# A change to a kernel

A Trainium2 kernel in Tile. Each change is traced through the code before it is run; then its result is given, and at the end why.

## The inputs

From the reference program:

~~~python
kernel_name = 'mk_gnn_preln_d1_gnn_r8_c1a144'
def setup_inputs(seed: int=0):
    np.random.seed(seed)
    _w = jnp.asarray
    def _rec_inputs():
        import jax
        import jax.numpy as jnp
        _gk = jax.random.key(seed)
        x = -0.0005121 + 1.001 * jax.random.normal(jax.random.fold_in(_gk, 1), (12500, 64), jnp.float32)
        _s = jax.random.randint(jax.random.fold_in(_gk, 2), (200000,), 0, 12500, jnp.int32)
        _d = jax.random.randint(jax.random.fold_in(_gk, 3), (200000,), 0, 12500, jnp.int32)
        _loop = jnp.arange(12500, dtype=jnp.int32)
        src = jnp.concatenate([_s, _d, _loop])
        dst = jnp.concatenate([_d, _s, _loop])
        _o = jnp.argsort(dst, stable=True)
        src = src[_o]
        dst = dst[_o]
        edge_attr_32 = -9.77346e-05 + 0.999888 * jax.random.normal(jax.random.fold_in(_gk, 12), (412500, 32), jnp.float32)
        return (x, src, dst, edge_attr_32)
    x, src, dst, edge_attr_32 = _rec_inputs()
    def _L0_gnn_setup():
        import jax, jax.numpy as jnp
        import numpy as np
        N_NODES = 6250
        N_EDGES = 200000
        NODE_DIM = 64
        EDGE_DIM = 32
        UNITS = 64
        def _glorot(key, shape):
            fan_in, fan_out = (shape[0], shape[1])
            lim = jnp.sqrt(6.0 / (fan_in + fan_out))
            return jax.random.uniform(key, shape, jnp.float32, -lim, lim)
        key = jax.random.key(seed)
        ks = jax.random.split(key, 16)
        msg_in = 2 * NODE_DIM + EDGE_DIM
        upd_in = NODE_DIM + UNITS
        return {'node_features': jax.random.normal(ks[0], (N_NODES, NODE_DIM), jnp.float32), 'edge_features': jax.random.normal(ks[1], (N_EDGES, EDGE_DIM), jnp.float32), 'senders': jax.random.randint(ks[2], (N_EDGES,), 0, N_NODES, jnp.int32), 'receivers': jnp.sort(jax.random.randint(ks[3], (N_EDGES,), 0, N_NODES, jnp.int32)), 'W1': _glorot(ks[4], (msg_in, UNITS)), 'b1': jnp.zeros((UNITS,), jnp.float32), 'W2': _glorot(ks[5], (UNITS, UNITS)), 'b2': jnp.zeros((UNITS,), jnp.float32), 'Wa1': _glorot(ks[6], (msg_in, UNITS)), 'ba1': jnp.zeros((UNITS,), jnp.float32), 'Wa2': _glorot(ks[7], (UNITS, 1)), 'ba2': jnp.zeros((1,), jnp.float32), 'Wu1': _glorot(ks[8], (upd_in, UNITS)), 'bu1': jnp.zeros((UNITS,), jnp.float32), 'Wu2': _glorot(ks[9], (UNITS, UNITS)), 'bu2': jnp.zeros((UNITS,), jnp.float32)}
    _L0_gnn_all = _L0_gnn_setup()
    _L0_gnn_in = {k: v for k, v in _L0_gnn_all.items() if k in ('W1', 'b1', 'W2', 'b2', 'Wa1', 'ba1', 'Wa2', 'ba2', 'Wu1', 'bu1', 'Wu2', 'bu2')}
    del _L0_gnn_all
    return {'x': x, 'src': src, 'dst': dst, 'edge_attr_32': edge_attr_32, 'L0_gnn_W1': _L0_gnn_in['W1'], 'L0_gnn_b1': _L0_gnn_in['b1'], 'L0_gnn_W2': _L0_gnn_in['W2'], 'L0_gnn_b2': _L0_gnn_in['b2'], 'L0_gnn_Wa1': _L0_gnn_in['Wa1'], 'L0_gnn_ba1': _L0_gnn_in['ba1'], 'L0_gnn_Wa2': _L0_gnn_in['Wa2'], 'L0_gnn_ba2': _L0_gnn_in['ba2'], 'L0_gnn_Wu1': _L0_gnn_in['Wu1'], 'L0_gnn_bu1': _L0_gnn_in['bu1'], 'L0_gnn_Wu2': _L0_gnn_in['Wu2'], 'L0_gnn_bu2': _L0_gnn_in['bu2']}
~~~

## The kernel

This version passes the check below. Parts that the changes do not touch are left out, as marked.

~~~python
from contextlib import ExitStack
import concourse.bass as bass
import concourse.tile as tile
from concourse import bass_isa, mybir
from concourse._compat import with_exitstack
from concourse.masks import make_identity
F32 = mybir.dt.float32
I32 = mybir.dt.int32
AF = mybir.ActivationFunctionType
ALU = mybir.AluOpType
AX = mybir.AxisListType
ENG = mybir.EngineType
PSUM = bass.MemoryType.PSUM
DRAM = bass.MemoryType.DRAM
P = 128
D = 64
DE = 32
U = 64
C = 2 * U
S1 = U + 1
K = 8
G = 16
R = 32
SHIFT = 8
W = R + SHIFT
WR = 64
H = K // 2
E2 = H * P
B = 4
NQ = 4
TABLES = 4
EPS = 1e-5
NEG = -3.0e38
BIG = 3.0e38
WHY = "a receiver's number; windows past the last node are padded"
@with_exitstack
def gnn_kernel(ctx: ExitStack, tc: tile.TileContext, n_edges, x, src, dst, dst_row, first, edge,
               W1, b1, W2, b2, Wa1, ba1, Wa2, ba2, Wu1, bu1, Wu2, bu2, out):
    nc = tc.nc
    NB = x.shape[0] // P
    T = src.shape[1]
    NG = T // K
    NP = NB * P
    CB = 14 if NB % 14 == 0 else 1
    full = n_edges // P
    const = ctx.enter_context(tc.tile_pool(name="const", bufs=1))
    dram = ctx.enter_context(tc.tile_pool(name="dram", bufs=1, space=DRAM))
    ts_d = dram.tile([NP, C], F32, name="ts_d")
    tr_d = dram.tile([NP + WR, C], F32, name="tr_d")
    hT_d = dram.tile([D, NB, P], F32, name="hT_d")
    bu_d = dram.tile([U, NB, P], F32, name="bu_d")
    xb_d = dram.tile([NP, D], F32, name="xb_d")
    ident = const.tile([P, P], F32, name="ident")
    make_identity(nc, ident)
    w_node = const.tile([D + 1, 2 * C + U], F32, name="w_node")
    nc.vector.memset(w_node[D:D + 1, C:2 * C], 0.0)
    nc.sync.dma_start(w_node[:D, 0:U], Wa1[0:D, :])
    nc.sync.dma_start(w_node[:D, U:C], W1[0:D, :])
    nc.sync.dma_start(w_node[D:D + 1, 0:U], ba1[None, :])
    nc.sync.dma_start(w_node[D:D + 1, U:C], b1[None, :])
    nc.scalar.dma_start(w_node[:D, C:C + U], Wa1[D:2 * D, :])
    nc.scalar.dma_start(w_node[:D, C + U:2 * C], W1[D:2 * D, :])
    nc.scalar.dma_start(w_node[:D, 2 * C:], Wu1[0:D, :])
    nc.scalar.dma_start(w_node[D:D + 1, 2 * C:], bu1[None, :])
    nc.vector.tensor_scalar(w_node[:, 0:2 * C], w_node[:, 0:2 * C], 0.5, None, op0=ALU.mult)
    we = const.tile([P, C], F32, name="we")
    nc.vector.memset(we, 0.0)
    for r in (0, 64, 96):
        nc.scalar.dma_start(we[r:r + DE, 0:U], Wa1[2 * D:, :])
        nc.scalar.dma_start(we[r:r + DE, U:], W1[2 * D:, :])
    nc.vector.tensor_scalar(we, we, 0.5, None, op0=ALU.mult)
    src_sb = const.tile([P, T], I32, name="src_sb")
    base_sb = const.tile([1, NG + 1], I32, name="base_sb")
    nc.scalar.dma_start(base_sb[:, :NG], first)
    def across(ap, n, name, dtype=F32, parts=P):
        t = const.tile([parts, n], dtype, name=name)
        nc.scalar.dma_start(t, bass.AP(tensor=ap.tensor, offset=ap.offset, ap=[[0, parts], [1, n]]))
        return t
    wa2 = across(Wa2, U, "wa2")
    ba2_c = across(ba2, 1, "ba2_c")
    bu2_r = across(bu2, D, "bu2_r")
    w2b = const.tile([S1, U], F32, name="w2b")
    nc.scalar.dma_start(w2b[:U, :], W2)
    nc.scalar.dma_start(w2b[U:S1, :], b2[None, :])
    wu1a = const.tile([U, U], F32, name="wu1a")
    nc.scalar.dma_start(wu1a, Wu1[D:, :])
    wu2 = const.tile([U, D], F32, name="wu2")
    nc.scalar.dma_start(wu2, Wu2)
    iota_w = const.tile([P, 2, W], F32, name="iota_w")
    nc.gpsimd.iota(iota_w, pattern=[[-SHIFT, 2], [1, W]], base=0, channel_multiplier=0,
                   allow_small_or_imprecise_dtypes=True)
    iota_p = const.tile([P, 1], F32, name="iota_p")
# ... lines 93 to 95 left out
    real = const.tile([P, K], F32, name="real")
# ... lines 97 to 99 left out
    unreal = const.tile([P, K], F32, name="unreal")
    nc.vector.tensor_scalar(unreal, real, 1.0, BIG, op0=ALU.subtract, op1=ALU.mult)
    zero = const.tile([P, P], F32, name="zero")
    nc.vector.memset(zero, 0.0)
    nc.scalar.dma_start(tr_d[NP:, :], zero[:WR, :])
    dloc = const.tile([P, T], F32, name="dloc")
    bj = const.tile([WR, NG, 2], F32, name="bj")
    far = const.tile([P, 3], F32, name="far")
    wrong = const.tile([P, 1], I32, name="wrong")
    gather = ctx.enter_context(tc.tile_pool(name="gather", bufs=8))
    with tc.tile_pool(name="node1", bufs=1) as node1, \
            tc.tile_pool(name="node", bufs=2) as node, \
            tc.tile_pool(name="node_ps", bufs=2, space=PSUM) as node_ps:
        x_v = x.rearrange("(p b) d -> p b d", b=NB)
        xcs = []
        for c in range(0, NB, CB):
            xc = node.tile([P, CB, D], F32, name="xc", bufs=3)
# ... lines 117 to 119 left out
        dst_sb = node1.tile([P, T], I32, name="dst_sb")
        nc.sync.dma_start(dst_sb, dst)
        base_p = node1.tile([P, NG], I32, name="base_p")
        nc.sync.dma_start(base_p, bass.AP(tensor=first.tensor, offset=first.offset,
                                          ap=[[0, P], [1, NG]]))
        hT = node1.tile([D + 1, NB, P], F32, name="hT")
        nc.gpsimd.memset(hT[D:D + 1], 1.0)
        def windows():
            nc.vector.tensor_tensor(dloc.rearrange("p (g k) -> p g k", k=K),
                                    dst_sb.rearrange("p (g k) -> p g k", k=K),
                                    base_p[:, :, None].to_broadcast([P, NG, K]), ALU.subtract)
            last4 = dloc.rearrange("p (g k) -> p g k", k=K)[:, :, H:]
            nc.vector.tensor_scalar(last4, last4, -float(SHIFT), None, op0=ALU.add)
            for h in range(2):
                nc.vector.tensor_scalar(bj[:, :, h], base_p[:WR, :], iota_p[:WR], float(SHIFT * h),
                                        op0=ALU.add, op1=ALU.add)
            fall = node1.tile([P, NG - 1], F32, name="fall")
            nc.vector.tensor_tensor(fall, base_p[:, :NG - 1], base_p[:, 1:], ALU.subtract)
            nc.vector.tensor_reduce(far[:, 2:3], fall, AX.X, ALU.max)
        for c in range(0, NB, CB):
# ... lines 140 to 142 left out
            mean = node.tile([P, CB], F32, name="mean")
            nc.vector.tensor_reduce(mean, xc, AX.X, ALU.add)
            nc.vector.tensor_scalar(mean, mean, 1.0 / D, None, op0=ALU.mult)
            xm = node.tile([P, CB, D], F32, name="xm")
            nc.vector.tensor_tensor(xm, xc, mean[:, :, None].to_broadcast([P, CB, D]), ALU.subtract)
            sq = node.tile([P, CB, D], F32, name="sq")
            nc.scalar.activation(sq, xm, AF.Square)
            rstd = node.tile([P, CB], F32, name="rstd")
# ... lines 151 to 154 left out
            h = node.tile([P, CB, D], F32, name="h")
            nc.vector.scalar_tensor_tensor(h, xm, 0.0, rstd[:, :, None].to_broadcast([P, CB, D]),
                                           op0=ALU.max, op1=ALU.mult)
            ts = node.tile([P, CB, C], F32, name="ts")
            for b in range(0, CB, 4):
                n = min(4, CB - b)
                pt = node_ps.tile([D, 4, P], F32, name="pt")
                for i in range(n):
                    nc.tensor.transpose(pt[:, i, :], h[:, b + i, :], ident)
                nc.vector.tensor_copy(hT[:D, c + b:c + b + n, :], pt[:, :n, :])
                pn = node_ps.tile([P, 4, C], F32, name="pn")
                for i in range(n):
                    nc.tensor.matmul(pn[:, i, :], hT[:, c + b + i, :], w_node[:, 0:C],
                                     start=True, stop=True)
                nc.scalar.copy(ts[:, b:b + n, :], pn[:, :n, :])
            nc.sync.dma_start(ts_d.rearrange("(p b) f -> p b f", b=NB)[:, c:c + CB, :], ts)
            nc.scalar.dma_start(hT_d[:, c:c + CB, :], hT[:D, c:c + CB, :])
        for c in range(0, NB, CB):
            tr = node.tile([P, CB, C], F32, name="tr")
            for b in range(0, CB, 4):
                n = min(4, CB - b)
                pn = node_ps.tile([P, 4, C], F32, name="pn")
                for i in range(n):
                    tc.keep_in_program_order(
                        nc.tensor.matmul(pn[:, i, :], hT[:, c + b + i, :], w_node[:, C:2 * C],
                                         start=True, stop=True))
                nc.vector.tensor_copy(tr[:, b:b + n, :], pn[:, :n, :])
            nc.scalar.dma_start(tr_d[:NP, :].rearrange("(p b) f -> p b f", b=NB)[:, c:c + CB, :], tr)
    one_pass(tc, n_edges, locals())
    again = nc.values_load(wrong[0:1, 0:1], min_val=0, max_val=1,
                           skip_runtime_bounds_check_because="it is the outcome of a comparison")
    with tc.If(again > 0):
        general(tc, n_edges, locals(), dst)
def node_bias(tc, b, v, work, ps):
    nc = tc.nc
    NB, w_node = v["NB"], v["w_node"]
    n = min(4, NB - b)
    hb = work.tile([D + 1, 4, P], F32, name="hb")
    nc.vector.memset(hb[D:, :, :], 1.0)
    nc.sync.dma_start(hb[:D, :n, :], v["hT_d"][:, b:b + n, :])
    pb = ps.tile([P, 4, P], F32, name="mt")
    nc.tensor.matmul(pb[:U, :n, :], w_node[:, 2 * C:], hb[:, :n, :], start=True, stop=True)
    bu = work.tile([U, 4, P], F32, name="bu")
    nc.scalar.copy(bu[:, :n, :], pb[:U, :n, :])
    nc.sync.dma_start(v["bu_d"][:, b:b + n, :], bu[:, :n, :])
def node_rest(tc, b, v, work):
    nc = tc.nc
    NB = v["NB"]
    n = min(4, NB - b)
    xt = work.tile([P, 4, P], F32, name="hb")[:, :n, :D]
    nc.sync.dma_start(xt, v["x"].rearrange("(p b) d -> p b d", b=NB)[:, b:b + n, :])
    nc.vector.tensor_tensor(xt, xt, v["bu2_r"][:, None, :].to_broadcast([P, n, D]), ALU.add)
    nc.sync.dma_start(v["xb_d"].rearrange("(p b) d -> p b d", b=NB)[:, b:b + n, :], xt)
def one_pass(tc, n_edges, v):
    nc = tc.nc
    NB, T, NG, NP, CB = (v[k] for k in ("NB", "T", "NG", "NP", "CB"))
    ident, iota_w, bj, dloc, src_sb, base_sb, real, unreal, far, wrong = (
        v[k] for k in ("ident", "iota_w", "bj", "dloc", "src_sb", "base_sb", "real", "unreal",
                       "far", "wrong"))
    ts_d, tr_d, bu_d, edge, dst_row = (v[k] for k in ("ts_d", "tr_d", "bu_d", "edge", "dst_row"))
    wa2, ba2_c, w2b, wu1a, wu2, we, gather = (
        v[k] for k in ("wa2", "ba2_c", "w2b", "wu1a", "wu2", "we", "gather"))
    ACTS, WINS, AHEAD = 8, 3, 2
    starts = list(range(0, NG - 1, B)) + [NG - 1]
    NS = len(starts)
    batch = [sum(1 for i in starts if i <= g) - 1 for g in range(NG)]
    size = [e - i for i, e in zip(starts, starts[1:] + [NG])]
    pin = tc.keep_in_program_order
    with ExitStack() as ctx:
        keep = ctx.enter_context(tc.tile_pool(name="keep", bufs=1))
        sums = keep.tile([P, NP + W], F32, name="sums")
        nmax = keep.tile([P, NS + 1], F32, name="nmax")
        nc.vector.memset(nmax[:, 0:1], BIG)
        scale = keep.tile([P, NS], F32, name="scale")
        total = keep.tile([P, 1], F32, name="total")
        nc.vector.memset(total, 0.0)
        start = keep.tile([P, 1], F32, name="start")
        nc.vector.memset(start[0:U], 0.0)
        nc.vector.memset(start[U:], BIG)
        wu2h = keep.tile([P, 2, D], F32, name="wu2h")
        nc.vector.memset(wu2h, 0.0)
        for h in range(2):
            nc.scalar.dma_start(wu2h[h * U:(h + 1) * U, h, :], wu2)
        nc.vector.tensor_scalar(wu2h, wu2h, 0.5, None, op0=ALU.mult)
        w2u = keep.tile([S1, U], F32, name="w2u")
        acts = [keep.tile([P, K, S1], F32, name=f"acts{i}") for i in range(ACTS)]
        for a in acts:
            nc.vector.memset(a[:, :, U:S1], 1.0)
        wins = [keep.tile([P, 2, 2, C], F32, name=f"wins{i}") for i in range(WINS)]
        for w in wins:
            nc.vector.memset(w, 0.0)
            for r in range(2):
                rows = slice(WR + r * DE, WR + (r + 1) * DE)
                nc.vector.tensor_copy(w[rows, :, r, :], we[rows, None, :].to_broadcast([DE, 2, C]))
        with tc.tile_pool(name="work2", bufs=2) as work2, \
                tc.tile_pool(name="small", bufs=3) as small, \
                tc.tile_pool(name="pre_ps", bufs=AHEAD + 1, space=PSUM) as pre_ps, \
                tc.tile_pool(name="one_ps", bufs=1, space=PSUM) as one_ps:
            pes, gss, lgs, ps_, psums, sps, pps, ohs, ees, mts = ({} for _ in range(10))
            w2t_ps = one_ps.tile([P, 4, P], F32, name="mt")[:U, 0, :S1]
            nc.tensor.transpose(w2t_ps, w2b, ident[:S1, :S1])
            w2t = small.tile([U, S1], F32, name="w2t", bufs=1)
            nc.vector.tensor_copy(w2t, w2t_ps)
            w2u_ps = one_ps.tile([P, 4, P], F32, name="mt")[:S1, 0, :U]
# ... lines 259 to 261 left out
            tr_w = bass.AP(tensor=tr_d.tensor, offset=tr_d.offset,
                           ap=[[C, NP + WR - SHIFT], [SHIFT * C, 2], [1, C]])
            def registers(g, engine, at):
                n = min(NQ, NG - g)
                _, regs = nc.values_load_multi_w_load_instructions(
                    base_sb[0:1, g:g + n], engines=[engine], min_val=0, max_val=NP - 1,
                    skip_runtime_bounds_check_because=WHY)
                for i in range(n):
                    at[g + i] = regs[i]
            def load(g):
# ... lines 272 to 274 left out
                gs = gss[g] = gather.tile([P, K, C], F32, name="gs")
# ... lines 276 to 279 left out
                if g % NQ == 0:
                    n = min(NQ, NG - g) * E2
                    eo = work2.tile([P, NQ, E2], F32, name="eo")
                    db = work2.tile([WR, NQ, E2], I32, name="db")
                    for i in range(g, min(g + NQ, NG)):
                        ees[i] = eo[:, i - g, :], db[:, i - g, :]
                    nc.sync.dma_start(eo.rearrange("p g e -> p (g e)")[WR:, :n],
                                      edge[:, g * E2:g * E2 + n])
                    for r in range(2):
                        nc.sync.dma_start(
                            db.rearrange("p g e -> p (g e)")[r * R:(r + 1) * R, :n],
                            bass.AP(tensor=dst_row.tensor, offset=dst_row[r:r + 1, g * E2:].offset,
                                    ap=[[0, R], [1, n]]))
                eo, db = ees.pop(g)
                win = wins[g % WINS]
                for r in range(2):
                    nc.sync.dma_start(win[r * R:(r + 1) * R, :, r, :],
                                      tr_w[bass.ds(at_sp[g], R), :, :])
                pin(nc.vector.tensor_tensor(
                    eo[:WR, :].rearrange("p (h e) -> p h e", h=2),
                    db.rearrange("p (h e) -> p h e", h=2),
                    bj[:, g, :, None].to_broadcast([WR, 2, E2 // 2]), ALU.is_equal))
                pe = pes[g] = pre_ps.tile([P, K, C], F32, name="pe")
                for q in range(H):
                    pin(nc.tensor.matmul(pe[:, 2 * q:2 * q + 2, :], eo[:, q * P:(q + 1) * P],
                                         win[:, q // 2, :, :], start=True, stop=True))
            def begin(g):
                pin(nc.vector.tensor_tensor(gss[g], pes[g], gss[g], ALU.add))
                pin(nc.scalar.activation(pes[g], gss[g], AF.Tanh))
            def end(g):
                s = batch[g]
                if g == starts[s]:
                    lgs[s] = small.tile([P, B * K], F32, name="lg")
                gs, th = gss.pop(g), pes.pop(g)
                pin(nc.vector.scalar_tensor_tensor(acts[g % ACTS][:, :, 0:U], th[:, :, U:C], 1.0,
                                                   gs[:, :, U:C], op0=ALU.add, op1=ALU.mult))
                att = work2.tile([P, K, U], F32, name="att")
                pin(nc.vector.scalar_tensor_tensor(att, th[:, :, 0:U], 1.0, gs[:, :, 0:U],
                                                   op0=ALU.add, op1=ALU.mult))
                pin(nc.vector.tensor_tensor(att, att, wa2[:, None, :].to_broadcast([P, K, U]),
                                            ALU.mult))
                k = (g - starts[s]) * K
                pin(nc.vector.tensor_reduce(lgs[s][:, k:k + K], att, AX.X, ALU.add))
                if g == starts[s] + size[s] - 1:
                    mts[s] = top(s)
            def top(s):
                n = size[s] * K
                lg = lgs[s]
                pin(nc.vector.tensor_tensor(lg[:, :n], lg[:, :n], ba2_c.to_broadcast([P, n]), ALU.add))
                if s == NS - 1:
                    pin(nc.vector.tensor_tensor(lg[:, n - K:n], lg[:, n - K:n], real, ALU.mult))
                    pin(nc.vector.tensor_tensor(lg[:, n - K:n], lg[:, n - K:n], unreal, ALU.add))
                mx = small.tile([P, 1], F32, name="mx")
                pin(nc.vector.tensor_reduce(mx, lg[:, :n], AX.X, ALU.max))
                mt = one_ps.tile([P, 4, P], F32, name="mt")[:, 0, :]
                pin(nc.tensor.transpose(mt, mx.to_broadcast([P, P]), ident))
                return mt
            def weigh(s):
                n = size[s] * K
                gm = small.tile([P, 1], F32, name="gm")
                pin(nc.vector.tensor_reduce(gm, mts.pop(s), AX.X, ALU.max, negate=True))
                pin(nc.vector.tensor_tensor(nmax[:, s + 1:s + 2], gm, nmax[:, s:s + 1], ALU.min))
                fall = small.tile([P, 1], F32, name="fall")
                pin(nc.vector.tensor_tensor(fall, nmax[:, s + 1:s + 2], nmax[:, s:s + 1], ALU.subtract))
                pin(nc.scalar.activation(scale[:, s:s + 1], fall, AF.Exp))
                p = ps_[s] = small.tile([P, B * K], F32, name="p")
                psum = small.tile([P, 1], F32, name="psum")
                pin(nc.scalar.activation(p[:, :n], lgs.pop(s)[:, :n], AF.Exp, bias=nmax[:, s + 1:s + 2],
                                         accum_out=psum))
                psums[s] = psum
            def same(g):
                oh = ohs[g] = work2.tile([P, K, W], F32, name="oh")
                pin(nc.vector.tensor_tensor(
                    oh.rearrange("p (h k) w -> p h k w", h=2),
                    dloc[:, g * K:(g + 1) * K].rearrange("p (h k) -> p h k", h=2)[:, :, :, None]
                    .to_broadcast([P, 2, H, W]),
                    iota_w[:, :, None, :].to_broadcast([P, 2, H, W]), ALU.is_equal))
            def by_node(g):
                k = (g - starts[batch[g]]) * K
                wt = work2.tile([P, K, W], F32, name="wt")
                pin(nc.vector.tensor_tensor(
                    wt, ohs.pop(g), ps_[batch[g]][:, k:k + K, None].to_broadcast([P, K, W]), ALU.mult))
                sp = sps[g] = one_ps.tile([S1, W], F32, name="sp")
                for j in range(K):
                    pin(nc.tensor.matmul(sp, acts[g % ACTS][:, j, :], wt[:, j, :],
                                         start=j == 0, stop=j == K - 1))
            def out_of(g):
                sp = sps[g]
                ss = sps[g] = work2.tile([S1, W], F32, name="ss")
                pin(nc.scalar.copy(ss, sp))
            def project(g):
                pp = pps[g] = one_ps.tile([P, 4, P], F32, name="mt")[:U, 0, :W]
                pin(nc.tensor.matmul(pp, w2u, sps.pop(g), start=True, stop=True))
            def put(g):
                if g % NQ == 0:
                    registers(g, ENG.DVE, at_dve)
# ... lines 376 to 378 left out
                if g == starts[s]:
                    pin(nc.vector.scalar_tensor_tensor(here, here, scale[:U, s:s + 1], pp,
                                                       op0=ALU.mult, op1=ALU.add))
                else:
                    pin(nc.vector.tensor_tensor(here, here, pp, ALU.add))
                pin(nc.vector.tensor_copy(sums[U:, bass.ds(at_dve[g], W)],
                                          nmax[U:, s + 1:s + 2].to_broadcast([P - U, W])))
            at, weighed = [None, None], [0]
            def weigh_upto(s):
                while weighed[0] <= s:
                    weigh(weighed[0])
                    weighed[0] += 1
            def sum_up(g):
                one, two = at
                if one is not None:
                    out_of(one)
                yield
                if two is not None:
                    put(two)
                yield
                if one is not None:
                    project(one)
                if g is not None:
                    s = batch[g]
                    weigh_upto(s)
                    same(g)
                    if g == starts[s]:
                        pin(nc.vector.scalar_tensor_tensor(total, total, scale[:, s:s + 1],
                                                           psums.pop(s), op0=ALU.mult, op1=ALU.add))
                    by_node(g)
                at[:] = g, one
                yield
            for g in range(AHEAD):
                load(g)
            done = 0
            for g in range(NG):
                more = None
                if done <= g - B - 1 and g < NG - 1 or g == NG - 2 and done < starts[batch[g]]:
                    more, done = sum_up(done), done + 1
                begin(g)
                if more:
                    next(more)
                if g < 4:
                    w = -(-(NP + W) // 4)
                    piece = sums[:, g * w:min((g + 1) * w, NP + W)]
                    pin(nc.scalar.activation(piece, start.to_broadcast([P, piece.shape[1]]), AF.Copy))
                if more:
                    next(more)
                if g + AHEAD < NG:
                    load(g + AHEAD)
                if more:
                    next(more)
                end(g)
                if batch[g] and g == starts[batch[g]]:
                    weigh_upto(batch[g] - 1)
                if g >= NG - 3:
                    upto = starts[batch[g]] - 1 if g == NG - 3 else g + 1
                    for i in list(range(done, upto)) + [None, None] * (g > NG - 3):
                        for _ in sum_up(i):
                            pass
                    done = max(done, upto)
                if g == min(30, NG):
                    pin(nc.vector.tensor_reduce(far[:, 0:1], dloc, AX.X, ALU.max))
                    pin(nc.vector.tensor_scalar(far[:, 0:1], far[:, 0:1], -float(R - 1), None,
                                                op0=ALU.add))
                if g == min(40, NG):
                    pin(nc.vector.tensor_reduce(far[:, 1:2], dloc, AX.X, ALU.min, negate=True))
                if g >= 16 and g // 4 - 4 < -(-NB // 4):
                    if g % 4 == 2:
                        node_bias(tc, (g // 4 - 4) * 4, v, work2, one_ps)
                    elif g % 4 == 0:
                        node_rest(tc, (g // 4 - 4) * 4, v, work2)
        with tc.tile_pool(name="upd1", bufs=1) as upd1, \
                tc.tile_pool(name="upd", bufs=3) as work, \
                tc.tile_pool(name="upd_ps", bufs=3, space=PSUM) as upd_ps:
            xb_v = v["xb_d"].rearrange("(p b) d -> p b d", b=NB)
            out_v = v["out"].rearrange("(p b) d -> p b d", b=NB)
            sv = sums[:, :NP].rearrange("f (p b) -> f b p", b=NB)
            last = nmax[:, NS:NS + 1]
            ones = upd1.tile([P, P], F32, name="ones")
            nc.vector.memset(ones, 1.0)
            all_ps = upd_ps.tile([P, P], F32, name="worst_ps", bufs=1)
            nc.tensor.matmul(all_ps[:, 0:1], ones, total, start=True, stop=True)
            inv = upd1.tile([P, 1], F32, name="inv")
            nc.vector.reciprocal(inv, all_ps[:, 0:1])
            assert NB % 2 == 0
            for c in range(0, NB, 2 * H):
                n = min(H, (NB - c) // 2)
                bu = work.tile([P, H, P], F32, name="bu_in")
                for h in range(2):
                    nc.sync.dma_start(bu[h * U:(h + 1) * U, :n, :], bu_d[:, c + h * n:c + (h + 1) * n, :])
                xb = work.tile([P, 2 * H, D], F32, name="xb")
                nc.sync.dma_start(xb[:, :2 * n, :], xb_v[:, c:c + 2 * n, :])
                fac = work.tile([U, 2 * H, P], F32, name="fac", bufs=2)
                nc.scalar.activation(fac[:, :2 * n, :], sv[U:, c:c + 2 * n, :], AF.Exp, bias=last[U:],
                                     scale=-1.0)
                uT = work.tile([P, H, P], F32, name="uT")
                for h in range(2):
                    cols = slice(h * n, (h + 1) * n)
                    nc.vector.scalar_tensor_tensor(
                        uT[h * U:(h + 1) * U, :n, :], sv[:U, c + h * n:c + (h + 1) * n, :], inv[:U],
                        fac[:, cols, :], op0=ALU.mult, op1=ALU.mult)
                nc.vector.tensor_tensor(uT[:, :n, :], uT[:, :n, :], bu[:, :n, :], ALU.add)
                th = work.tile([P, H, P], F32, name="th", bufs=2)
                nc.scalar.activation(th[:, :n, :], uT[:, :n, :], AF.Tanh, scale=0.5)
                nc.vector.scalar_tensor_tensor(uT[:, :n, :], th[:, :n, :], 1.0, uT[:, :n, :],
                                               op0=ALU.add, op1=ALU.mult)
                po = upd_ps.tile([P, H, 2, D], F32, name="po")
                for i in range(n):
                    nc.tensor.matmul(po[:, i, :, :], uT[:, i, :], wu2h, start=True, stop=True)
                res = work.tile([P, 2 * H, D], F32, name="res")
                nc.vector.tensor_tensor(res[:, :2 * n, :].rearrange("p (h i) d -> p i h d", h=2),
                                        po[:, :n, :, :],
                                        xb[:, :2 * n, :].rearrange("p (h i) d -> p i h d", h=2), ALU.add)
                nc.sync.dma_start(out_v[:, c:c + 2 * n, :], res[:, :2 * n, :])
            worst = upd1.tile([P, 1], F32, name="worst")
            nc.vector.tensor_reduce(worst, far, AX.X, ALU.max)
            worst_ps = upd_ps.tile([P, P], F32, name="worst_ps", bufs=1)
            nc.tensor.transpose(worst_ps, worst.to_broadcast([P, P]), ident)
            nc.vector.tensor_reduce(worst, worst_ps, AX.X, ALU.max)
            two = [work.tile([P, 2 * H, D], F32, name="res") for _ in range(3)]
            for t in two:
                nc.vector.tensor_scalar(t[:, 0, 0:1], worst, 0.0, None, op0=ALU.is_gt)
            nc.vector.tensor_tensor(two[0][:, 0, 0:1], two[0][:, 0, 0:1], two[1][:, 0, 0:1], ALU.max)
            nc.vector.tensor_tensor(wrong, two[0][:, 0, 0:1], two[2][:, 0, 0:1], ALU.max)
def general(tc, n_edges, v, dst):
    nc = tc.nc
    NB, T, NG, NP, CB, full = (v[k] for k in ("NB", "T", "NG", "NP", "CB", "full"))
    ident, src_sb, ts_d, tr_d, edge, dram = (
        v[k] for k in ("ident", "src_sb", "ts_d", "tr_d", "edge", "dram"))
    wa2, ba2_c, bu2_r, w2b, wu1a, wu2, bu_d, w_edge = (
        v[k] for k in ("wa2", "ba2_c", "bu2_r", "w2b", "wu1a", "wu2", "bu_d", "we"))
    with ExitStack() as ctx:
        keep = ctx.enter_context(tc.tile_pool(name="keep_g", bufs=1))
        act_d = dram.tile([P, T, S1], F32, name="act_d")
        sum_d = [dram.tile([NP + P, S1], F32, name=f"sum_d{r}") for r in range(TABLES)]
        before = keep.tile([P, P], F32, name="before")
        nc.vector.memset(before, 1.0)
        nc.gpsimd.affine_select(before, before, pattern=[[-1, P]], compare_op=ALU.is_gt, fill=0.0,
                                base=0, channel_multiplier=1)
        spare = keep.tile([P, 1], F32, name="spare")
        nc.gpsimd.iota(spare, pattern=[[0, 1]], base=NP, channel_multiplier=1,
                       allow_small_or_imprecise_dtypes=True)
        dst_sb = keep.tile([P, T], I32, name="dst_g")
        nc.sync.dma_start(dst_sb, dst)
        dstf = keep.tile([P, T], F32, name="dstf")
        nc.vector.tensor_copy(dstf, dst_sb)
        logit = keep.tile([P, T], F32, name="logit")
        zero = keep.tile([P, 9 * S1], F32, name="zero_g")
        nc.vector.memset(zero, 0.0)
        rows = (NP + P) // P
        for r in range(TABLES):
            flat = sum_d[r].rearrange("(p b) f -> p (b f)", p=P)
            for b in range(0, rows, 9):
                n = min(9, rows - b) * S1
                nc.scalar.dma_start(flat[:, b * S1:b * S1 + n], zero[:, :n])
        with tc.tile_pool(name="bu_g", bufs=2) as work, \
                tc.tile_pool(name="bu_g_ps", bufs=2, space=PSUM) as bu_ps:
            for b in range(0, NB, 4):
                node_bias(tc, b, v, work, bu_ps)
        with tc.tile_pool(name="gather_g", bufs=2) as gather, \
                tc.tile_pool(name="edge_g", bufs=2) as work, \
                tc.tile_pool(name="edge_g_ps", bufs=2, space=PSUM) as edge_ps:
            for g in range(0, T, G):
                ng = min(G, T - g)
                et = work.tile([DE, 2, G // 2 * P], F32, name="et")
# ... lines 545 to 547 left out
                act = work.tile([P, G, S1], F32, name="act")
                nc.vector.memset(act[:, :, U:S1], 1.0)
                for k in range(0, ng, K):
                    gs = gather.tile([P, K, C], F32, name="gs_g")
                    gd = gather.tile([P, K, C], F32, name="gd_g")
# ... lines 553 to 558 left out
                    pe = edge_ps.tile([P, K, C], F32, name="pe_g")
# ... lines 560 to 566 left out
                    att = work.tile([P, K, U], F32, name="att_g")
# ... lines 568 to 576 left out
        top = keep.tile([P, 1], F32, name="top")
        nc.vector.tensor_reduce(top, logit, AX.X, ALU.max)
        top_all = keep.tile([P, 1], F32, name="top_all")
        nc.gpsimd.partition_all_reduce(top_all, top, P, bass_isa.ReduceOp.max)
        nc.vector.tensor_scalar(top_all, top_all, -1.0, None, op0=ALU.mult)
        nc.scalar.activation(logit, logit, AF.Exp, bias=top_all)
        total = keep.tile([P, 1], F32, name="total_g")
        nc.vector.tensor_reduce(total, logit, AX.X, ALU.add)
        inv = keep.tile([P, 1], F32, name="inv_g")
        nc.gpsimd.partition_all_reduce(inv, total, P, bass_isa.ReduceOp.add)
        nc.vector.reciprocal(inv, inv)
        with tc.tile_pool(name="sums_g", bufs=2) as work, \
                tc.tile_pool(name="sums_g_ps", bufs=2, space=PSUM) as sums_ps:
            for g in range(0, T, G):
                ng = min(G, T - g)
                act = work.tile([P, G, S1], F32, name="act")
                nc.sync.dma_start(act[:, :ng, :], act_d[:, g:g + ng, :])
                for k in range(0, ng, K):
                    t = g + k
                    mine = dstf[:, t:t + K]
                    row = sums_ps.tile([P, K, P], F32, name="row")
                    for j in range(K):
                        nc.tensor.transpose(row[:, j, :], dstf[:, t + j:t + j + 1].to_broadcast([P, P]), ident)
                    same = work.tile([P, K, P], F32, name="same")
                    nc.vector.tensor_tensor(same, row, mine[:, :, None].to_broadcast([P, K, P]), ALU.is_equal)
                    weight = work.tile([P, K, P], F32, name="weight")
# ... lines 603 to 605 left out
                    later = work.tile([P, K], F32, name="later")
                    nc.vector.tensor_reduce(later, same, AX.X, ALU.max)
                    away = work.tile([P, K], F32, name="away")
                    nc.vector.tensor_scalar(away, mine, -1.0, spare, op0=ALU.mult, op1=ALU.add)
                    nc.vector.tensor_tensor(away, away, later, ALU.mult)
                    to = work.tile([P, K], I32, name="to")
                    nc.vector.tensor_tensor(to, away, mine, ALU.add)
                    ps = sums_ps.tile([P, K, P], F32, name="ps_g")
# ... lines 614 to 616 left out
                    sm = work.tile([P, K, S1], F32, name="sm")
# ... lines 618 to 626 left out
        with tc.tile_pool(name="upd_g", bufs=2) as work, \
                tc.tile_pool(name="upd_g_ps", bufs=2, space=PSUM) as upd_ps:
            for c in range(0, NB, CB):
                part = work.tile([P, TABLES, CB, S1], F32, name="part")
# ... lines 631 to 634 left out
                xc = work.tile([P, CB, D], F32, name="xc_g")
                nc.sync.dma_start(xc, x_v[:, c:c + CB, :])
                res = work.tile([P, CB, D], F32, name="res_g")
                for b in range(0, CB, 4):
                    n = min(4, CB - b)
                    pa = upd_ps.tile([S1, 4, P], F32, name="pa")
                    for i in range(n):
                        nc.tensor.transpose(pa[:, i, :], part[:, 0, b + i, :], ident)
                    sT = work.tile([S1, 4, P], F32, name="sT")
                    nc.vector.tensor_copy(sT[:, :n, :], pa[:, :n, :])
                    pg = upd_ps.tile([U, 4, P], F32, name="pg")
                    nc.tensor.matmul(pg[:, :n, :], w2b, sT[:, :n, :], start=True, stop=True)
                    aT = work.tile([U, 4, P], F32, name="aT")
                    nc.vector.tensor_scalar(aT[:, :n, :], pg[:, :n, :], inv[:U], None, op0=ALU.mult)
                    pu = upd_ps.tile([U, 4, P], F32, name="pu_g")
                    nc.tensor.matmul(pu[:, :n, :], wu1a, aT[:, :n, :], start=True, stop=True)
                    uT = work.tile([U, 4, P], F32, name="uT_g")
                    bb = work.tile([U, 4, P], F32, name="bb_g")
# ... lines 653 to 655 left out
                    po = upd_ps.tile([P, 4, D], F32, name="po_g")
# ... lines 657 to 662 left out
_WEIGHTS = ["W1", "b1", "W2", "b2", "Wa1", "ba1", "Wa2", "ba2", "Wu1", "bu1", "Wu2", "bu2"]
def kernel(x, src, dst, edge_attr_32, **weights):
# ... lines 665 to 667 left out
    x, src, dst, edge = (np.asarray(a) for a in (x, src, dst, edge_attr_32))
    n, e = x.shape[0], src.shape[0]
    nb = -(-n // P)
    t = -(-e // (P * K)) * K
    def padded(a, rows, mode="constant"):
        return np.pad(a, [(0, rows - a.shape[0])] + [(0, 0)] * (a.ndim - 1), mode=mode)
    dst_row = padded(dst, t * P, "edge")
# ... lines 675 to 687 left out
    args = [nc.dram_tensor(k, v.shape, mybir.dt.from_np(v.dtype), kind="ExternalInput").ap()
            for k, v in arrays.items()]
    out = nc.dram_tensor("out_0_dram", (nb * P, D), F32, kind="ExternalOutput").ap()
# ... lines 691 to 695 left out
~~~

## The check

Each version is built for the chip and then run in the instruction-level simulator with its race detector on. The run must end, and the outputs must be finite and agree with the reference within bounds. A version can fail by a data race, a semaphore race, a deadlock, NaN or inf, wrong values, a read of memory that it has not written, or a refusal by the build. The simulator fills memory that was never written with NaN and refuses most reads of bytes that still belong to an earlier tile. Tile gives a tile its slot at its first write; tiles of one tag take their slots in the order in which the code first writes them, while other ready work may be reordered; a deadlock over slots is found when the kernel is built.

## Change 1, to the kernel above

~~~diff
--- before.py
+++ after.py
@@ -49,6 +49,7 @@
     tr_d = dram.tile([NP + WR, C], F32, name="tr_d")
     hT_d = dram.tile([D, NB, P], F32, name="hT_d")
     bu_d = dram.tile([U, NB, P], F32, name="bu_d")
+    bq_d = dram.tile([U, NP], F32, name="bq_d")
     xb_d = dram.tile([NP, D], F32, name="xb_d")
     ident = const.tile([P, P], F32, name="ident")
     make_identity(nc, ident)
@@ -185,7 +186,7 @@
                            skip_runtime_bounds_check_because="it is the outcome of a comparison")
     with tc.If(again > 0):
         general(tc, n_edges, locals(), dst)
-def node_bias(tc, b, v, work, ps):
+def node_bias(tc, b, v, work, ps, quads=False):
     nc = tc.nc
     NB, w_node = v["NB"], v["w_node"]
     n = min(4, NB - b)
@@ -195,8 +196,12 @@
     pb = ps.tile([P, 4, P], F32, name="mt")
     nc.tensor.matmul(pb[:U, :n, :], w_node[:, 2 * C:], hb[:, :n, :], start=True, stop=True)
     bu = work.tile([U, 4, P], F32, name="bu")
-    nc.scalar.copy(bu[:, :n, :], pb[:U, :n, :])
-    nc.sync.dma_start(v["bu_d"][:, b:b + n, :], bu[:, :n, :])
+    if quads and n == 4:
+        nc.scalar.copy(bu.rearrange("u b p -> u (b p)").rearrange("u (p b) -> u b p", b=4), pb[:U])
+    else:
+        nc.scalar.copy(bu[:, :n, :], pb[:U, :n, :])
+    to = v["bq_d"].rearrange("u (b p) -> u b p", p=P) if quads else v["bu_d"]
+    nc.sync.dma_start(to[:, b:b + n, :], bu[:, :n, :])
 def node_rest(tc, b, v, work):
     nc = tc.nc
     NB = v["NB"]
@@ -211,11 +216,11 @@
     ident, iota_w, bj, dloc, src_sb, base_sb, real, unreal, far, wrong = (
         v[k] for k in ("ident", "iota_w", "bj", "dloc", "src_sb", "base_sb", "real", "unreal",
                        "far", "wrong"))
-    ts_d, tr_d, bu_d, edge, dst_row = (v[k] for k in ("ts_d", "tr_d", "bu_d", "edge", "dst_row"))
+    ts_d, tr_d, bq_d, edge, dst_row = (v[k] for k in ("ts_d", "tr_d", "bq_d", "edge", "dst_row"))
     wa2, ba2_c, w2b, wu1a, wu2, we, gather = (
         v[k] for k in ("wa2", "ba2_c", "w2b", "wu1a", "wu2", "we", "gather"))
     ACTS, WINS, AHEAD = 8, 3, 2
-    starts = list(range(0, NG - 1, B)) + [NG - 1]
+    starts = list(range(0, NG - 3, B)) + [NG - 3, NG - 2, NG - 1]
     NS = len(starts)
     batch = [sum(1 for i in starts if i <= g) - 1 for g in range(NG)]
     size = [e - i for i, e in zip(starts, starts[1:] + [NG])]
@@ -311,8 +316,11 @@
                 if g == starts[s]:
                     lgs[s] = small.tile([P, B * K], F32, name="lg")
                 gs, th = gss.pop(g), pes.pop(g)
-                pin(nc.vector.scalar_tensor_tensor(acts[g % ACTS][:, :, 0:U], th[:, :, U:C], 1.0,
-                                                   gs[:, :, U:C], op0=ALU.add, op1=ALU.mult))
+                def message():
+                    pin(nc.vector.scalar_tensor_tensor(acts[g % ACTS][:, :, 0:U], th[:, :, U:C], 1.0,
+                                                       gs[:, :, U:C], op0=ALU.add, op1=ALU.mult))
+                if g < NG - 1:
+                    message()
                 att = work2.tile([P, K, U], F32, name="att")
                 pin(nc.vector.scalar_tensor_tensor(att, th[:, :, 0:U], 1.0, gs[:, :, 0:U],
                                                    op0=ALU.add, op1=ALU.mult))
@@ -322,6 +330,8 @@
                 pin(nc.vector.tensor_reduce(lgs[s][:, k:k + K], att, AX.X, ALU.add))
                 if g == starts[s] + size[s] - 1:
                     mts[s] = top(s)
+                if g == NG - 1:
+                    message()
             def top(s):
                 n = size[s] * K
                 lg = lgs[s]
@@ -413,10 +423,12 @@
             done = 0
             for g in range(NG):
                 more = None
-                if done <= g - B - 1 and g < NG - 1 or g == NG - 2 and done < starts[batch[g]]:
+                if done <= g - B - 1 or g >= NG - 3 and done < g:
                     more, done = sum_up(done), done + 1
+                if more and g == NG - 1:
+                    next(more)
                 begin(g)
-                if more:
+                if more and g < NG - 1:
                     next(more)
                 if g < 4:
                     w = -(-(NP + W) // 4)
@@ -431,11 +443,13 @@
                 end(g)
                 if batch[g] and g == starts[batch[g]]:
                     weigh_upto(batch[g] - 1)
-                if g >= NG - 3:
-                    upto = starts[batch[g]] - 1 if g == NG - 3 else g + 1
-                    for i in list(range(done, upto)) + [None, None] * (g > NG - 3):
+                if g >= NG - 4:
+                    upto = g + (-3, -1, 0, 1)[g - NG + 4]
+                    for i in list(range(done, upto)) + [None, None] * (g == NG - 1):
                         for _ in sum_up(i):
                             pass
+                        if i == done and g < NG - 1:
+                            weigh_upto(batch[g])
                     done = max(done, upto)
                 if g == min(30, NG):
                     pin(nc.vector.tensor_reduce(far[:, 0:1], dloc, AX.X, ALU.max))
@@ -443,9 +457,17 @@
                                                 op0=ALU.add))
                 if g == min(40, NG):
                     pin(nc.vector.tensor_reduce(far[:, 1:2], dloc, AX.X, ALU.min, negate=True))
+                if g == min(44, NG):
+                    worst = small.tile([P, 1], F32, name="worst", bufs=1)
+                    pin(nc.vector.tensor_reduce(worst, far, AX.X, ALU.max))
+                    worst_ps = one_ps.tile([P, 4, P], F32, name="mt")[:, 0, :]
+                    pin(nc.tensor.transpose(worst_ps, worst.to_broadcast([P, P]), ident))
+                if g == min(45, NG):
+                    pin(nc.vector.tensor_reduce(worst, worst_ps, AX.X, ALU.max))
+                    pin(nc.vector.tensor_scalar(wrong, worst, 0.0, None, op0=ALU.is_gt))
                 if g >= 16 and g // 4 - 4 < -(-NB // 4):
                     if g % 4 == 2:
-                        node_bias(tc, (g // 4 - 4) * 4, v, work2, one_ps)
+                        node_bias(tc, (g // 4 - 4) * 4, v, work2, one_ps, quads=True)
                     elif g % 4 == 0:
                         node_rest(tc, (g // 4 - 4) * 4, v, work2)
         with tc.tile_pool(name="upd1", bufs=1) as upd1, \
@@ -453,54 +475,45 @@
                 tc.tile_pool(name="upd_ps", bufs=3, space=PSUM) as upd_ps:
             xb_v = v["xb_d"].rearrange("(p b) d -> p b d", b=NB)
             out_v = v["out"].rearrange("(p b) d -> p b d", b=NB)
-            sv = sums[:, :NP].rearrange("f (p b) -> f b p", b=NB)
+            sv = sums[:, :NP].rearrange("f (p b) -> f p b", b=NB)
             last = nmax[:, NS:NS + 1]
             ones = upd1.tile([P, P], F32, name="ones")
             nc.vector.memset(ones, 1.0)
-            all_ps = upd_ps.tile([P, P], F32, name="worst_ps", bufs=1)
+            all_ps = upd_ps.tile([P, P], F32, name="all_ps", bufs=1)
             nc.tensor.matmul(all_ps[:, 0:1], ones, total, start=True, stop=True)
             inv = upd1.tile([P, 1], F32, name="inv")
             nc.vector.reciprocal(inv, all_ps[:, 0:1])
-            assert NB % 2 == 0
+            assert NB % (2 * H) in (0, 2)
             for c in range(0, NB, 2 * H):
                 n = min(H, (NB - c) // 2)
-                bu = work.tile([P, H, P], F32, name="bu_in")
+                bu = work.tile([P, P * H], F32, name="bu_in")[:, :P * n]
                 for h in range(2):
-                    nc.sync.dma_start(bu[h * U:(h + 1) * U, :n, :], bu_d[:, c + h * n:c + (h + 1) * n, :])
+                    nc.sync.dma_start(bu[h * U:(h + 1) * U], bq_d[:, (c + h * n) * P:(c + (h + 1) * n) * P])
                 xb = work.tile([P, 2 * H, D], F32, name="xb")
                 nc.sync.dma_start(xb[:, :2 * n, :], xb_v[:, c:c + 2 * n, :])
-                fac = work.tile([U, 2 * H, P], F32, name="fac", bufs=2)
-                nc.scalar.activation(fac[:, :2 * n, :], sv[U:, c:c + 2 * n, :], AF.Exp, bias=last[U:],
-                                     scale=-1.0)
-                uT = work.tile([P, H, P], F32, name="uT")
+                fac = work.tile([U, P * 2 * H], F32, name="fac", bufs=2)[:, :P * 2 * n].rearrange(
+                    "u (p b) -> u p b", b=2 * n)
+                nc.scalar.activation(fac, sv[U:, :, c:c + 2 * n], AF.Exp, bias=last[U:], scale=-1.0)
+                uT = work.tile([P, P * H], F32, name="uT")[:, :P * n]
+                uv = uT.rearrange("u (p b) -> u p b", b=n)
                 for h in range(2):
-                    cols = slice(h * n, (h + 1) * n)
                     nc.vector.scalar_tensor_tensor(
-                        uT[h * U:(h + 1) * U, :n, :], sv[:U, c + h * n:c + (h + 1) * n, :], inv[:U],
-                        fac[:, cols, :], op0=ALU.mult, op1=ALU.mult)
-                nc.vector.tensor_tensor(uT[:, :n, :], uT[:, :n, :], bu[:, :n, :], ALU.add)
-                th = work.tile([P, H, P], F32, name="th", bufs=2)
-                nc.scalar.activation(th[:, :n, :], uT[:, :n, :], AF.Tanh, scale=0.5)
-                nc.vector.scalar_tensor_tensor(uT[:, :n, :], th[:, :n, :], 1.0, uT[:, :n, :],
-                                               op0=ALU.add, op1=ALU.mult)
+                        uv[h * U:(h + 1) * U], sv[:U, :, c + h * n:c + (h + 1) * n], inv[:U],
+                        fac[:, :, h * n:(h + 1) * n], op0=ALU.mult, op1=ALU.mult)
+                nc.vector.tensor_tensor(uT, uT, bu, ALU.add)
+                th = work.tile([P, P * H], F32, name="th", bufs=2)[:, :P * n]
+                nc.scalar.activation(th, uT, AF.Tanh, scale=0.5)
+                nc.vector.scalar_tensor_tensor(uT, th, 1.0, uT, op0=ALU.add, op1=ALU.mult)
                 po = upd_ps.tile([P, H, 2, D], F32, name="po")
                 for i in range(n):
-                    nc.tensor.matmul(po[:, i, :, :], uT[:, i, :], wu2h, start=True, stop=True)
+                    nc.tensor.matmul(po[:, i, :, :], uv[:, :, i], wu2h, start=True, stop=True)
                 res = work.tile([P, 2 * H, D], F32, name="res")
                 nc.vector.tensor_tensor(res[:, :2 * n, :].rearrange("p (h i) d -> p i h d", h=2),
                                         po[:, :n, :, :],
                                         xb[:, :2 * n, :].rearrange("p (h i) d -> p i h d", h=2), ALU.add)
                 nc.sync.dma_start(out_v[:, c:c + 2 * n, :], res[:, :2 * n, :])
-            worst = upd1.tile([P, 1], F32, name="worst")
-            nc.vector.tensor_reduce(worst, far, AX.X, ALU.max)
-            worst_ps = upd_ps.tile([P, P], F32, name="worst_ps", bufs=1)
-            nc.tensor.transpose(worst_ps, worst.to_broadcast([P, P]), ident)
-            nc.vector.tensor_reduce(worst, worst_ps, AX.X, ALU.max)
-            two = [work.tile([P, 2 * H, D], F32, name="res") for _ in range(3)]
-            for t in two:
-                nc.vector.tensor_scalar(t[:, 0, 0:1], worst, 0.0, None, op0=ALU.is_gt)
-            nc.vector.tensor_tensor(two[0][:, 0, 0:1], two[0][:, 0, 0:1], two[1][:, 0, 0:1], ALU.max)
-            nc.vector.tensor_tensor(wrong, two[0][:, 0, 0:1], two[2][:, 0, 0:1], ALU.max)
+            for _ in range(3):
+                pin(nc.vector.memset(work.tile([P, 2 * H, D], F32, name="res")[:, 0, 0:1], 0.0))
 def general(tc, n_edges, v, dst):
     nc = tc.nc
     NB, T, NG, NP, CB, full = (v[k] for k in ("NB", "T", "NG", "NP", "CB", "full"))
~~~

### Trace

1. The hunks in order.
 - A new DRAM tile `bq_d` `[U, NP]`.
 - `node_bias` gains `quads`, a permuted copy into `bu`, and a DMA to `bq_d`.
 - `starts` changes, and with it `NS`, `batch`, `size`, and the columns of `nmax` and `scale`.
 - `end` delays the `acts` write for the last group.
 - The main loop has new conditions for `sum_up`, new tail lists and early `weigh_upto`.
 - `worst` goes to `small` and `worst_ps` to tag `mt` at g = 44 and 45; `wrong` is written there.
 - The update phase is laid out (p b), with tags `bu_in`, `fac`, `uT`, `th`. The final block becomes three memsets on tag `res`.

2. Sizes: 12500 rows give NB = 98 and NP = 12544. With 412500 edges, T = 403*8 = 3224 and NG = 403. `range(0, NG - 3, B)` runs 0..396, then 400, 401, 402, so NS = 103. Batch 99 is 396..399; batches 100, 101 and 102 have size 1. No group is missing, no size exceeds B, and `nmax` has 104 columns, so `nmax[:, NS:NS + 1]` is column 103, written by `weigh(102)`.

3. Bias layout. For n = 4 the output view is element p*4+b of `bu`, and the input `pb[:U]` is `[64, 4, 128]`; shapes agree. The DMA puts these 512 values flat at columns b*128 onwards. The reader takes `(c + h*n)*P` for n*P columns: c = 0, h = 1 gives columns 512..1023, the quad b = 4. In `uv` (p b) with b = 4 the index is p*4+i, which matches. Last trip: b = 96, n = 2 takes the else branch, block-major. The reader at c = 96 has n = (98-96)//2 = 1, so columns 96*128 and 97*128, plain p order. `NB % 8` is 2, so the assertion holds.

4. Is all of `bq_d` written? The calls with g % 4 == 2 run from g = 18 to 114, giving b = 0..96, so all 98 blocks are filled. `general` calls `node_bias` without `quads` and fills `bu_d` itself before use.

5. Update operands. `fac` is `[64, 128, 2n]`, as is `sv[U:, :, c:c+2n]`. `uv[h*U:...]`, `sv[:U, :, ...]` and the `fac` slice are all `[64, 128, n]`; both SBUF tensor inputs start at partition 0. The stationary `uv[:, :, i]` is `[128, 128]` with a 4-element step, in SBUF with partitions in dim 0. Its row h*U+u, column p, is block c+h*n+i, which `"p (h i) d -> p i h d"` expects. `po` is one bank times three, `all_ps` one more: four of eight.

6. Can the tail deadlock on tag `mt` (one slot)? Each holder's reader must come, in pinned VectorE order, before the next holder's reader.
 - g = 399: `sum_up(394)` writes pp393, `top(99)` writes mt99. `upto` = 396, so `sum_up(395)` does `put(393)`, writes pp394, and then `weigh_upto(99)` reads mt99. Readers: pp393, mt99, then pp394 at g = 400.
 - g = 400: `more` is `sum_up(396)`: `put(394)`, pp395 written. `top(100)` writes mt100. The list is [397, 398]: `put(395)`, pp396 written, `weigh(100)`, then `put(396)`, pp397 written.
 - g = 401: `sum_up(399)` does `put(397)` and writes pp398; `top(101)`; list [400]: `put(398)`, pp399 written, `weigh(101)`.
 - g = 402: `sum_up(401)` does `put(399)` and writes pp400; `top(102)`; `sum_up(402)` does `put(400)`, writes pp401, and runs `weigh(102)`.
 - The two None trips do `out_of(402)`, `put(401)`, `project(402)`, then `put(402)`.
 Reader order equals writer order throughout.

7. Does VectorE block before a `weigh` on PE work queued behind the waiting `project`? At g = 400 the instructions between `put(395)` and `weigh(100)` are `same(397)` and `wt(397)`. `wt` has two slots and needs the matmuls of `by_node(395)`, queued before project(395). The same distance of two holds at 399, 401 and 402. `sp` has one slot: `by_node(397)` needs `out_of(396)`, already ahead on ScalarE. `out_of(397)` follows the exps of `weigh(100)`, which depend on VectorE only. No cycle closes.

8. The three-slot tags: p(100) needs p(97), whose last reader is `by_node(391)`; p(101) needs p(98), last read by 395; p(102) needs p(99), last read by `by_node(399)` at g = 401. `lg(102)` needs lg(99), read at g = 399. `psum` values are popped at 396, 400, 401 and 402, each after its `weigh`. All earlier in program order.

9. Weighing early: could `put(395)` use a maximum that has moved on? It uses column `s + 1` of its own batch, and `scale[:, s]` likewise; `total` is multiplied once per batch, in order. Parts of `put` are left out (the `here` and pp lines), but the printed uses are per-s columns.

10. `message()` for g = 402 writes `acts[2]` after `top(102)`; the previous reader is `by_node(394)` and the next reader `by_node(402)` follows in `sum_up(402)`. `pes` 402 stays live until then, and no later load wants its slot.
 The generator at g = 402: first `next` before `begin`, one skipped, then two more. That is three, and `at[:]` is set before the third yield.

11. `worst` at g = 44: `far` column 0 is written at 30, column 1 at 40, and column 2 in `windows()`, whose call lies among left-out lines but which the old code needed too. Slot order: pp38 (g = 44), worst_ps (44), pp39 (45). Readers: `put(38)` at 45, the reduce after `end(45)`, `put(39)` at 46. `weigh(10)` reads its mt at 44 before `put(38)`. Between, `wt(40)` needs `by_node(38)`, issued at 43. `node_bias` comes at 46. PSUM: `pre_ps` 3*2 banks, plus `mt` and `sp`, makes 8, unchanged. `is_gt` into an I32 tile gives 0 or 1, inside the bounds of `values_load`.

12. The removed final block tied `wrong` to the `res` slots, hence to output DMAs. Now the three memsets take `res` slots after those DMAs have read them. `wrong` no longer waits for them, but the `If` is a discrete unit, and Tile orders the `out` writes inside it against earlier ones. The memset tiles are never read.

13. SBUF space grows by one `[P, 1]` tile and a column each in `nmax` and `scale`; small growth.

14. No fault was found. The riskiest access is the single `mt` slot in the tail, closed by `if i == done and g < NG - 1: weigh_upto(batch[g])`, which at g = 399, 400 and 401 places the reading of the maximum ahead of the next `put`. Residual doubt sits in unseen lines of `put` and in access patterns of the strided stationary operand. The forecast is a pass.

Verdict before the run: it passes the check (chance of passing: 88 in 100).

### Result

The version passed the check. It also gave the right result on a Trainium2 chip.

## Why change 1 passed

A near version deadlocked:

~~~text
DeadlockException: Deadlock detected!
Tile mt_28602 (needed by I-28603, InstMatmult from kernel.py::382) is waiting for a slot of tag 'mt' (without tag= or offset=, a tile's tag is its name) of pool 'one_ps' (bufs=1); all of that tag's slots are held by mt_28596.
If the tiles on a line above must be live at the same time, raise bufs= for their tag or give some of them another tag.
  line 704, in kernel: with tile.TileContext(nc) as tc:
~~~

From that version to this one:

~~~diff
--- before.py
+++ after.py
@@ -449,5 +449,5 @@
                         for _ in sum_up(i):
                             pass
-                        if i == done and NG - 3 <= g < NG - 1:
+                        if i == done and g < NG - 1:
                             weigh_upto(batch[g])
                     done = max(done, upto)
@@ -514,5 +514,5 @@
                 nc.sync.dma_start(out_v[:, c:c + 2 * n, :], res[:, :2 * n, :])
             for _ in range(3):
-                nc.vector.memset(work.tile([P, 2 * H, D], F32, name="res")[:, 0, 0:1], 0.0)
+                pin(nc.vector.memset(work.tile([P, 2 * H, D], F32, name="res")[:, 0, 0:1], 0.0))
 def general(tc, n_edges, v, dst):
     nc = tc.nc
~~~

The easiest place to break is the single `mt` slot of `one_ps` (`bufs=1`) in the tail, where `top` and `project` share it.

At g = 399, `top(99)` takes the slot after pp393 and `sum_up(395)` queues pp394 behind it. Only `weigh(99)` frees the slot. The line `if i == done and g < NG - 1:` with `weigh_upto(batch[g])` puts that read right after `sum_up(395)`. `put(394)` comes later, in `sum_up(396)` at g = 400.

The near version asked `NG - 3 <= g`, which excludes g = 399. `weigh(99)` then came only in the third part of `sum_up(396)`, behind `put(394)` on pinned VectorE. `put(394)` needs pp394, pp394 needs the slot of mt99, and mt99 waits for `weigh(99)`: a cycle.

The message shows a matmul's `mt` waiting on another `mt` in that one slot. Counted by the diff's line numbers, line 382 is the matmul of `project`; the two tiles are then most likely pp394 of `project(394)` and the transpose tile of `top(99)`. The other line that differs pins the `res` memsets of the update phase, which never touch `mt`. The rule comes from the message and the check's text: a tag's slot goes on in writing order and only after its reads. Pinned program order closes the cycle. The near version's failure was found while building, so it gives no program for a chip.

The trace in hindsight. The forecast was right. Step 6 decided it: it placed the read of mt99 between `put(393)` and `put(394)`, and step 14 named the very condition that differs in the near version. Recounting the tail gives the same order: lists [395], [397, 398], [400], then 402 with two None trips. 

Step 9 rested on left-out lines of `put`, step 11 on the left-out call of `windows()`, and the claim in step 12 about the `If` on how Tile orders blocks. The result settles the doubts of step 14, the unseen parts of `put` and the strided stationary operand, for these inputs, in the simulator and on the chip.

To carry over. When a change reschedules a software pipeline whose stages share a one-slot tag under pinned order, list the slot's writers and readers for every tail trip, and check that each holder's read precedes the pinned read of the next holder. Test the first trip that the tail's condition includes or leaves out.
